# A change to a kernel

A Trainium2 kernel in raw Bass. Each change is traced through the code before it is run; then its result is given, and at the end why.

## The inputs

From the reference program:

~~~python
kernel_name = 'mk_vit_tower_cls_d1_tok_img1024_r4_bb9454'
~~~

The reference program's inputs, by name, type and shape:

~~~text
x: float32 [32, 3, 256, 256]
cls_tok: float32 [1, 1, 256]
L0_tok_scharr: float32 [2, 1, 3, 3]
L0_attn_w_qkv: float32 [256, 768]
L0_attn_b_qkv: float32 [768]
L0_attn_w_out: float32 [256, 256]
L0_attn_b_out: float32 [256]
L0_ffn_clip_x: float32 [1]
L0_ffn_clip_down: float32 [1]
L0_ffn_w_gate: float32 [704, 256]
L0_ffn_w_up: float32 [704, 256]
L0_ffn_w_down: float32 [256, 704]
~~~

## The kernel

This version passes the check below. Parts that the changes do not touch are left out, as marked.

~~~python
import concourse.bass as bass
from concourse import mybir
from contextlib import ExitStack
import numpy as np
B, CH, IMG, D = 32, 3, 256, 256
T = IMG + 1
H, HD = 16, 16
I = 704
P = 128
QT = IMG // P
KC = D // P
KT = 3
KW = P
KFIRST = [0, KW, T - KW]
KEYS = [KW] * KT
Q0 = [0] + [KW * k - 1 for k in range(1, KT)]
QN = [IMG - q for q in Q0]
QAT = [sum(QN[:k]) for k in range(KT)]
QEND = QAT[-1] + QN[-1]
Q_SLOT, K_SLOT = (0, 1, 2, 0, 1, 0), (0, 0, 0, 1, 1, 2)
NS = len(Q_SLOT)
SR = NS * HD
S1, S0 = 0, T
SD = S0 + 1 - (S1 + P + 1)
GB, GR = 8, IMG // 8
GK = GR + 2
GRAY = (0.2989, 0.587, 0.114)
EPS = 1e-5
NEG = -1e30
QMAX = 127.0
MAGIC = 1.5 * 2.0 ** 23
IT = (I + P - 1) // P
IW = [min(P, I - P * k) for k in range(IT)]
TB = 512
NB = B * IMG // TB
C_ID, C_MS, C_SEL = 0, P, 2 * P
C_BAND = C_SEL + 2 * P
C_END = C_BAND + 3 * GR
def gst_row(dx, i):
    return GR * dx + i if i < GR else 3 * GR + 2 * dx + i - GR
# ... lines 41 to 49 left out
    for dy in range(3):
# ... lines 51 to 54 left out
def head_at(i):
    return 8 * (i % 2) + i // 2
def vit_tower(nc, x, cls_tok, scharr, w_qkv, b_qkv, w_out, b_out, clip_x, clip_down,
              w_gate, w_up, w_down, table, out):
    fp32, bf16 = mybir.dt.float32, mybir.dt.bfloat16
    ALU, ACT, AX = mybir.AluOpType, mybir.ActivationFunctionType, mybir.AxisListType
    gray_dram = nc.dram_tensor("gray_dram", [IMG + 2, IMG + 2], fp32, kind="Internal").ap()
    ctx = ExitStack()
    with ctx:
        def sb(name, shape, dt=fp32):
            return ctx.enter_context(nc.sbuf_tensor(name, shape, dt))
        def sem(name):
            return ctx.enter_context(nc.semaphore(name))
# ... lines 68 to 70 left out
        colmax = sb("colmax", [P, B * QT + 1])
        tab = sb("tab", [P, C_END])
        ident = tab[:, C_ID:C_ID + P]
        half = sb("half", [P, QT])
        one = sb("one", [P, P])
        crow = sb("crow", [1, 4, D])
# ... lines 77 to 85 left out
        qpart = qpart_[:, :].rearrange("p (s c t) -> p s c t", s=3, c=KC)
        wgT, wuT = [w[:, 0:KC * I].rearrange("p (c i) -> p c i", c=KC) for w in (kpart_, qpart_)]
        qst_ = sb("qst0", [P, H, IMG], bf16)
        qst = [qst_[0:SR + 2, :, :]]
        wdT = qst_[:, 0:IT, :]
        wsc = [sb("wg_sc", [P, IT]), sb("wu_sc", [P, IT]), sb("wd_sc", [P, KC])]
        winv = [sb("wg_inv", [P, IT]), sb("wu_inv", [P, IT]), sb("wd_inv", [P, KC])]
        sdiag = sb("sdiag", [P, KC, P])
        clip = sb("clip", [P, 2])
        attention = ctx.enter_context(ExitStack())
        def sb(name, shape, dt=fp32):
            return attention.enter_context(nc.sbuf_tensor(name, shape, dt))
        ident_b = sb("ident_b", [P, P], bf16)
        mask_s = sb("mask_s", [P, QT, P], bf16)
        wqkv = sb("wqkv", [P, KC, 3 * D])
        wop = sb("wop", [P, KC, D])
        bo_row = sb("bo_row", [P, D])
        bqk = sb("bqk", [P, 6])
        bq4 = sb("bq4", [P, KC])
        bv_row = sb("bv_row", [P, D])
        taps = sb("taps", [3 * GK, 2, 3])
        cw = sb("cw", [3 * GK, 2, GR])
        ccol = sb("ccol", [P, KC])
        kcls = sb("kcls", [P, 2, KC])
        vcls = sb("vcls", [1, D])
        vlast = sb("vlast", [1, D])
# ... lines 112 to 121 left out
        ve2 = sb("ve2", [P, QT])
        passed = sb("passed", [P, QT])
        tick = sb("tick", [P, 4, QT])
        xhat = sb("xhat", [P, QT, D])
        x2 = sb("x2", [P, QT, D])
        wo = x2
        edge = sb("edge", [P, QT, D])
        xT = sb("xT", [P, KC, T])
        qr = sb("qr", [P, KC, IMG])
        kst = [sb(f"kst{i}", [SR + 2, H, T], bf16) for i in range(2)]
        qst.append(sb("qst1", [SR + 2, H, IMG], bf16))
        vaug = [sb(f"vaug{i}", [P, KT, H, 32]) for i in range(2)]
        mneg = sb("mneg", [P, QT, 2, 2, H // 2])
        mtop = sb("mtop", [P, 2, QT, H // 2], bf16)
        mpart = [sb(f"mpart{i}", [H, IMG], bf16) for i in range(2)]
        prob = sb("prob", [P, 2, 4, 512])
        yun = sb("yun", [P, 4, IMG])
        yn = sb("yn", [P, KC, IMG])
        den = sb("den", [H, IMG])
        def pb(name, shape):
            return attention.enter_context(nc.psum_tensor(name, shape, fp32))
        SX = pb("SX", [P, 2, 512])
        ST = pb("ST", [P, 2, 512])
        G = pb("G", [P, 2, 512])
        M = [pb(f"M{i}", [P, 512]) for i in range(2)]
        s_const = sem("s_const")
        s_wo = sem("s_wo")
        s_zero = sem("s_zero")
        s_init = sem("s_init")
        s_prep = sem("s_prep")
        s_bq4 = sem("s_bq4")
        s_cst = sem("s_cst")
# ... lines 154 to 178 left out
        s_done = sem("s_done")
        max_done = sem("max_done")
        mT_done = sem("mT_done")
        m_top, m_low = sem("m_top"), sem("m_low")
# ... lines 183 to 194 left out
        ln2 = sem("ln2")
        rs2_done = sem("rs2_done")
        x2_step = sem("x2_step")
        LN = 7
        XS = 4
        def wait(eng, s, b, per, k):
            if isinstance(b, int):
                if 0 <= b < B:
                    eng.wait_ge(s, b * per + k)
            else:
                eng.wait_ge(s, b * per + k)
        def wait2(eng, s, b, par, per):
            if not isinstance(b, int):
                eng.wait_ge(s[par], (b - par) * (per // 2) + per)
            elif 0 <= b < B:
                eng.wait_ge(s[par], per * (b // 2 + 1))
        def valid(b):
            return not isinstance(b, int) or 0 <= b < B
        LAST = 6
        HEAD, TAIL = 8, B - 2
        def pipeline(eng, step, head=HEAD, tail=TAIL, end=B + LAST):
            for n in range(head):
                step(n, n % 2)
            with eng.Fori(head // 2, tail // 2) as pair:
                for par in range(2):
                    step(pair * 2 + par, par)
            for n in range(tail, end):
                step(n, n % 2)
        def rows2(b):
            return slice(2 * b, 2 * b + 2) if isinstance(b, int) else bass.ds(b * 2, 2)
        def row_of(b, t):
            return slice(2 * b + t, 2 * b + t + 1) if isinstance(b, int) else bass.ds(b * 2 + t, 1)
# ... lines 227 to 229 left out
        TW = [(w, k) for w in range(2) for k in range(IT)] + [(2, k) for k in range(KC)]
        def w_ready(w, k):
            return w * (1 + 2 * 2 + 2 * IT) + (1 + 2 * 2 if w < 2 else 1 + 2) + 2 * (k + 1)
        W_READY = w_ready(2, KC - 1) + KC
        FIN = B + LAST - 1
        N_CONST, N_WO, N_INIT = 25, 10, 4 + 2 * (2 + KT - 1)
        block = attention.enter_context(nc.Block())
        @block.sync
        def _(sp):
            def const(dst, src, slow=False):
                sp.dma_start(dst, src, allow_slow_non_contiguous=slow).then_inc(s_const, 16)
            const(tab[:, :], table)
# ... lines 242 to 272 left out
            for col in (0, IMG + 1):
                for t in range(QT):
                    sp.dma_start(gray_dram[1 + P * t:1 + P * t + P, col:col + 1],
                                 zero[:, 0:1], allow_slow_non_contiguous=True).then_inc(s_zero, 16)
            sp.wait_ge(s_zero, 16 * 8)
            xv = x.rearrange("b c (t p) w -> b p c t w", p=P)
            def load_x(b, par):
                src = xv[b] if isinstance(b, int) else xv[bass.ds(b, 1)].rearrange("o p c t w -> (o p) c t w")
                for c in range(CH):
                    sp.dma_start(xin[par][:, c, :, :], src[:, c]).then_inc(x_loaded[par], 16)
            load_x(0, 0)
            def max_rows(b, par, half_):
                if valid(b):
                    wait(sp, msplit, b, 2, half_ + 1)
                    for i in range(2):
                        sp.dma_start(qst[par][SR + i:SR + i + 1, 8 * half_:8 * half_ + 8, :],
                                     mpart[half_][8 * i:8 * i + 8, :]).then_inc(m_loaded[half_], 16)
            def step(n, par):
                bW, bC, bP, bS, bT, bO = n - 1, n - 2, n - 3, n - 4, n - 5, n - 6
                odd = 1 - par
                max_rows(bT, odd, 1)
                if valid(bW):
                    wait(sp, gray_step, bW, 2, 2)
                    wait(sp, gst_loaded, bC, 96, 96)
                    for t in range(QT):
                        sp.dma_start(gray_dram[1 + P * t:1 + P * t + P, 1:1 + IMG],
                                     gray[:, t, :]).then_inc(gray_saved, 16)
                if valid(n + 1):
                    wait(sp, gray_step, bW, 2, 2)
                    load_x(n + 1, odd)
                if valid(bW):
                    wait(sp, gray_saved, bW, 32, 32)
                    wait(sp, conv_done, bC, 2, 2)
                    for dx in range(3):
                        for row, k, at in ((0, GR, GR * dx), (GR, 2, 3 * GR + 2 * dx)):
                            src = bass.AP(gray_dram.tensor, dx + row * (IMG + 2),
                                          [[IMG + 2, k], [GR * (IMG + 2), GB], [1, IMG]])
                            sp.dma_start(gst[at:at + k, :, :], src).then_inc(gst_loaded, 16)
                max_rows(bS, par, 0)
                if valid(bS):
                    wait(sp, v_last, bS, 1, 1)
                    wait(sp, pv_done, bT - 1, 4, 4)
                    sp.dma_start(vaug[par][KW - 1:KW, KT - 1, :, 0:HD], vlast[:, :].rearrange("p (h d) -> p h d", d=HD)
                                 ).then_inc(v_placed[par], 16)
                if valid(bP):
                    wait(sp, sT_done, bT, 8, 8)
                    wait(sp, k_low, bP, 1, 1)
                    for s, i in enumerate(K_SLOT):
                        sp.dma_start(kst[odd][s:SR:NS, :, :], kpart[:, i, :, :]).then_inc(kst_loaded[odd], 16)
                if valid(bT):
                    wait(sp, yun_ready, bT, 2, 2)
                    for j in range(4):
                        sp.dma_start(den[4 * j:4 * j + 4, :], yun[32 * j + HD:32 * j + HD + 1, :, :]
                                     ).then_inc(den_moved, 16)
                def query_rows(slots):
                    if valid(bP):
                        for s in slots:
                            sp.dma_start(qst[odd][s:SR:NS, :, :], qpart[:, Q_SLOT[s], :, :]
                                         ).then_inc(qst_loaded[odd], 16)
                wait(sp, q_low, bP, 1, 1)
                query_rows(range(0, 3))
                if valid(bT):
                    wait(sp, den_moved, bT, 64, 64)
                    for j in range(4):
                        sp.dma_start(yun[32 * j + HD:32 * j + 2 * HD, 0:4:2, :], yun[32 * j:32 * j + HD, 1:4:2, :]
                                     ).then_inc(y_moved, 16)
                query_rows(range(3, 6))
                if isinstance(n, int) and n == B + 1:
                    for src, dst in ((w_gate, wraw[0]), (w_up, wraw[1])):
                        sp.dma_start(dst[:, 0:IT - 1, :], src[0:P * (IT - 1)].rearrange("(k p) d -> p k d", p=P)
                                     ).then_inc(w_loaded, 16)
                        sp.dma_start(dst[0:IW[-1], IT - 1, :], src[P * (IT - 1):I]).then_inc(w_loaded, 16)
                if isinstance(n, int) and n == B + 2:
                    sp.dma_start(wraw[2][:, :, :], w_down.rearrange("(k p) i -> p k i", p=P)).then_inc(w_loaded, 16)
                    for i, c in enumerate((clip_x, clip_down)):
                        sp.dma_start(clip[:, i:i + 1], c.rearrange("(o n) -> o n", o=1).broadcast_to([P, 1])
                                     ).then_inc(w_loaded, 16)
            pipeline(sp, step)
        @block.gpsimd
        def _(pool):
            count = [0]
            def fill(dst, value):
                nc.gpsimd.memset(dst, value).then_inc(s_init, 1)
                count[0] += 1
                pool.wait_ge(s_init, count[0])
# ... lines 358 to 366 left out
            pool.wait_ge(s_cst, 3)
            nc.gpsimd.tensor_tensor(cstat[:, 7:8], cstat[:, 7:8], half[0:1, 0:1], ALU.pow).then_inc(s_crs, 1)
            def select(b, g):
                if valid(b):
                    wait(pool, ticked, b - 1, 4, g + 1)
                    wait(pool, exp_done, b, 8, 2 * g + 2)
                    nc.gpsimd.tensor_tensor(tick[:, g, :], half[:, :], half[:, :], ALU.add).then_inc(ticked, 1)
                    p = prob[:, g % 2, :, 0:2 * IMG].rearrange("p j (k q) -> p j k q", k=2)[:, :, :, 0:P - 1]
                    nc.gpsimd.affine_select(p, p, [[0, 4], [-1, 2], [1, P - 1]], ALU.is_ge, 0.0, base=1,
                                            channel_multiplier=-1).then_inc(sel_done, 1)
            def step(n, par):
                bC, bP, bS, bT, bO = n - 2, n - 3, n - 4, n - 5, n - 6
                select(bT, 1)
                if valid(bS):
                    wait(pool, v_first, bS, 2, 1)
                    row = vcls[:, :].rearrange("p (h d) -> p h d", d=HD)
                    unit = one[0:1, 0:HD].rearrange("p (o d) -> p o d", o=1).broadcast_to([1, H, HD])
                    nc.gpsimd.tensor_tensor(vaug[par][0:1, 0, :, 0:HD], row, unit, ALU.mult).then_inc(v_ready, 1)
                if valid(bP):
                    wait(pool, kx_ready, bP, 4, 4)
                    wait(pool, k_low, bP - 1, 1, 1)
                    nc.gpsimd.tensor_tensor(kr[:, :, 1:T], kx[:, :, 1:T], kpart[:, 0, :, 1:T], ALU.subtract
                                            ).then_inc(k_rest, 1)
                select(bT, 2)
                if valid(bP):
                    wait(pool, k_mid, bP, 1, 1)
                    nc.gpsimd.tensor_tensor(kpart[:, 2, :, 1:T], kr[:, :, 1:T], kpart[:, 1, :, 1:T], ALU.subtract
                                            ).then_inc(k_low, 1)
                    wait(pool, qx_ready, bP, 4, 4)
                    wait(pool, q_low, bP - 1, 1, 1)
                    nc.gpsimd.tensor_tensor(qr[:, :, :], qx[:, :, :], qpart[:, 0, :, :], ALU.subtract
                                            ).then_inc(q_rest, 1)
                if valid(bC):
                    wait(pool, ln1, bC, LN, LN)
                    wait(pool, xhat_done, bC - 1, 2, 2)
                    nc.gpsimd.tensor_tensor(rs1[:, :], ve1[:, :], half[:, :], ALU.pow).then_inc(rs1_done, 1)
                select(bT, 3)
                if valid(bP):
                    wait(pool, q_mid, bP, 1, 1)
                    nc.gpsimd.tensor_tensor(qpart[:, 2, :, :], qr[:, :, :], qpart[:, 1, :, :], ALU.subtract
                                            ).then_inc(q_low, 1)
                select(bS, 0)
                if valid(bO):
                    wait(pool, ln2, bO, LN, LN)
                    wait(pool, x2_step, bO - 1, XS, XS)
                    nc.gpsimd.tensor_tensor(rstd2[:, rows2(bO)], ve2[:, :], half[:, :], ALU.pow
                                            ).then_inc(rs2_done, 1)
                if valid(n):
                    wait(pool, gray_scaled, n, 3, 3)
                    wait(pool, gray_saved, n - 1, 32, 32)
                    src = lambda c: xin[par][:, c, :, :]
                    nc.gpsimd.tensor_tensor(gray[:, :, :], src(0), src(1), ALU.add).then_inc(gray_step, 1)
                    wait(pool, gray_step, n, 2, 1)
                    nc.gpsimd.tensor_tensor(gray[:, :, :], gray[:, :, :], src(2), ALU.add).then_inc(gray_step, 1)
            pipeline(pool, step)
        @block.scalar
        def _(act):
            act.wait_ge(s_const, 16 * N_CONST)
            nc.scalar.mul(bq4[:, :], bqk[:, 0:KC], HD ** -0.5).then_inc(s_bq4, 1)
            act.wait_ge(s_bq4, 1)
            act.wait_ge(s_prep, 11)
            def step(n, par):
                bC, bP, bS, bT = n - 2, n - 3, n - 4, n - 5
                def exponential(b, u):
                    if valid(b):
                        g = u // 2
                        wait(act, sT_done, b, 8, u + 1)
                        if u % 2 == 0:
                            if g >= 2:
                                wait(act, pv_done, b, 4, g - 1)
                            else:
                                wait(act, pv_done, b - 1, 4, 3 + g)
                        nc.scalar.activation(prob[:, g % 2, 2 * (u % 2):2 * (u % 2) + 2, 0:QEND],
                                             ST[:, :, 0:QEND], ACT.Exp).then_inc(exp_done, 1)
                def keys(m):
                    if valid(bP):
                        wait(act, k_done, bP, 2, m + 1)
                        if m == 0:
                            wait(act, k_rest, bP - 1, 1, 1)
                            wait2(act, kst_loaded, bP - 1, par, 96)
                        bias = bqk[:, KC + m:KC + m + 1]
                        nc.scalar.activation(kpart[:, 0, m, 1:T], M[m][:, 0:IMG], ACT.Identity, bias=bias
                                             ).then_inc(kx_ready, 1)
                        nc.scalar.activation(kx[:, m, 1:T], M[m][:, 0:IMG], ACT.Identity, bias=bias
                                             ).then_inc(kx_ready, 1)
                def queries(m):
                    if valid(bP):
                        wait(act, q_done, bP, 2, m + 1)
                        if m == 0:
                            wait(act, q_rest, bP - 1, 1, 1)
                            wait2(act, qst_loaded, bP - 1, par, 96)
                        nc.scalar.activation(qpart[:, 0, m, :], M[0][:, 0:IMG], ACT.Identity,
                                             bias=bq4[:, m:m + 1], scale=HD ** -0.5).then_inc(qx_ready, 1)
                        nc.scalar.activation(qx[:, m, :], M[0][:, 0:IMG], ACT.Identity,
                                             bias=bq4[:, m:m + 1], scale=HD ** -0.5).then_inc(qx_ready, 1)
                def absolute(t):
                    if valid(bC):
                        wait(act, conv_done, bC, 2, t + 1)
                        if t == 0:
                            wait(act, ln1, bC - 1, LN, 1)
                        nc.scalar.activation(habs[:, t, :, :], M[1][:, :].rearrange("p (f w) -> p f w", f=2),
                                             ACT.Abs, scale=0.5).then_inc(abs_done, 1)
                def unnormalised(k):
                    if valid(bT):
                        wait(act, pv_done, bT, 4, 2 * k + 2)
                        if k == 0:
                            wait(act, yn_done, bT - 1, 1, 1)
                        nc.scalar.copy(yun[:, 2 * k:2 * k + 2, :], G[:, k, :].rearrange("p (g t) -> p g t", g=2)
                                       ).then_inc(yun_ready, 1)
# ... lines 476 to 511 left out
            for i, (w, k) in enumerate(TW):
                act.wait_ge(w_pe, i + 1)
                if w < 2:
                    dst = (wgT, wuT)[w][:, :, P * k:P * k + IW[k]]
                    nc.scalar.activation(dst, SX[:, i % 2, 0:2 * P].rearrange("p (c i) -> p c i", c=KC)[:, :, 0:IW[k]],
                                         ACT.Copy, bias=-MAGIC).then_inc(w_copied, 1)
                else:
                    src = (SX, ST)[k]
                    nc.scalar.activation(wdT[:, 0:4, P * k:P * k + P],
                                         src[:, 0, :].rearrange("p (i o) -> p i o", o=P), ACT.Copy, bias=-MAGIC)
                    nc.scalar.activation(wdT[:, 4, P * k:P * k + P], src[:, 1, 0:P], ACT.Copy, bias=-MAGIC)
                    nc.scalar.activation(wdT[0:IW[-1], 5, P * k:P * k + P], src[0:IW[-1], 1, P:2 * P],
                                         ACT.Copy, bias=-MAGIC).then_inc(w_copied, 1)
        @block.vector
        def _(dve):
            dve.wait_ge(s_const, 16 * N_CONST)
            dve.wait_ge(s_init, N_INIT)
            wqk_raw = habs[:, :, :, :].rearrange("p t f w -> p t (f w)")
            for c in range(KC):
                for m in range(2 * KC):
                    last = nc.vector.tensor_copy(
                        wqkv[:, c, P * m:P * m + P].rearrange("p (d h) -> p d h", d=HD),
                        wqk_raw[:, c, P * m:P * m + P].rearrange("p (h d) -> p d h", d=HD))
            last.then_inc(s_prep, 1)
            nc.vector.tensor_copy(ident_b[:, :], ident).then_inc(s_prep, 1)
            for t in range(QT):
                nc.vector.tensor_copy(mask_s[:, t, :], tab[:, C_MS:C_MS + P]).then_inc(s_prep, 1)
            for f in range(2):
                for dy in range(3):
                    band = tab[0:3 * GK, C_BAND + GR * dy:C_BAND + GR * dy + GR]
                    dve.wait_ge(s_prep, 4 + 3 * f + dy)
                    if dy == 0:
                        nc.vector.tensor_scalar(cw[:, f, :], band, taps[:, f, dy:dy + 1], None, ALU.mult
                                                ).then_inc(s_prep, 1)
                    else:
                        nc.vector.scalar_tensor_tensor(cw[:, f, :], band, taps[:, f, dy:dy + 1], cw[:, f, :],
                                                       ALU.mult, ALU.add).then_inc(s_prep, 1)
            nc.vector.bn_stats(cstat[:, 0:6], crow[:, 0, :]).then_inc(s_cst, 1)
            dve.wait_ge(s_cst, 1)
            nc.vector.bn_aggr(cstat[:, 6:8], cstat[:, 0:6]).then_inc(s_cst, 1)
            dve.wait_ge(s_cst, 2)
            nc.vector.tensor_scalar(cstat[:, 7:8], cstat[:, 7:8], EPS, None, ALU.add).then_inc(s_cst, 1)
            dve.wait_ge(s_crs, 1)
            nc.vector.tensor_scalar(crow[:, 1, :], crow[:, 0, :], cstat[:, 6:7], cstat[:, 7:8],
                                    ALU.subtract, ALU.mult).then_inc(s_cst, 1)
            dve.wait_ge(s_cpe, 1)
            nc.vector.tensor_copy(xT[:, :, 0], G[:, 0, 0:KC]).then_inc(s_cst, 1)
            dve.wait_ge(s_cpe, 2)
            nc.vector.tensor_tensor(ccol[:, :], G[:, 0, 4:4 + KC], bqk[:, 2 * KC:3 * KC], ALU.add).then_inc(s_cst, 1)
            nc.vector.tensor_tensor(kcls[:, 0, :], G[:, 0, 8:8 + KC], bqk[:, KC:2 * KC], ALU.add).then_inc(s_kcls, 1)
            nc.vector.tensor_tensor(vcls[:, :], G[0:1, 1, D:2 * D], bv_row[0:1, :], ALU.add).then_inc(s_kcls, 1)
            dve.wait_ge(s_kcls, 2)
            nc.vector.tensor_copy(kpart[:, 0, :, 0], kcls[:, 0, :]).then_inc(s_kcls, 1)
# ... lines 565 to 569 left out
            nc.vector.tensor_tensor(kpart[:, 2, :, 0], kcls[:, 1, :], kpart[:, 1, :, 0], ALU.subtract
                                    ).then_inc(s_prep, 1)
            dve.wait_ge(s_cpe, 3)
            nc.vector.tensor_tensor(crow[:, 3, :], G[0:1, 1, 0:D], crow[:, 2, :], ALU.add).then_inc(s_cst, 1)
            dve.wait_ge(s_cst, 7)
            nc.vector.tensor_tensor(crow[:, 3, :], crow[:, 3, :], crow[:, 0, :], ALU.add).then_inc(s_cst, 1)
            dve.wait_ge(s_cst, 8)
            nc.vector.bn_stats(cstat[:, 0:6], crow[:, 3, :]).then_inc(s_cst, 1)
            dve.wait_ge(s_cst, 9)
            nc.vector.bn_aggr(cstat[:, 6:8], cstat[:, 0:6]).then_inc(s_cst, 4)
            def maxima(b, u):
                if valid(b):
                    wait(dve, s_done, b, 8, u + 1)
                    if u == 0:
                        wait(dve, mT_done, b - 1, 2, 2)
                    at = slice(2 * (u % 4), 2 * (u % 4) + 2)
                    nc.vector.tensor_reduce(mneg[:, 0, u // 4, 0, at], SX[:, :, S0:S0 + P + 1], AX.X, ALU.max,
                                            negate=True)
                    nc.vector.tensor_reduce(mneg[:, 1, u // 4, 0, at], SX[:, :, S1:S1 + T], AX.X, ALU.max,
                                            negate=True).then_inc(max_done, 1)
                    if u % 4 == 3:
                        m = mneg[:, :, u // 4, 0, :]
                        wait(dve, max_done, b, 8, u + 1)
                        nc.vector.tensor_copy(mtop[:, u // 4, :, :], m).then_inc(m_top, 1)
                        wait(dve, m_top, b, 2, u // 4 + 1)
                        nc.vector.tensor_tensor(mneg[:, :, u // 4, 1, :], m, mtop[:, u // 4, :, :], ALU.subtract
                                                ).then_inc(m_low, 1)
            def split(b, half_):
                if valid(b):
                    wait(dve, mT_done, b, 2, half_ + 1)
                    wait(dve, m_loaded[half_], b - 1, 32, 32)
                    nc.vector.tensor_copy(mpart[half_][:, :], M[1][0:H, 0:IMG]).then_inc(msplit, 1)
            bo2 = bo_row[:, :].rearrange("p (o d) -> p o d", o=1).broadcast_to([P, QT, D])
            def stats(b, rows, s, st, ag, var, ve, free, bias=None):
                wait(dve, s, b, LN, 1)
                if bias is None:
                    nc.vector.tensor_copy(passed[:, :], half[:, :])
                for t in range(QT):
                    nc.vector.bn_stats(st[:, t, :], rows(t)).then_inc(s, 1)
                wait(dve, s, b, LN, 3)
                if bias is not None:
                    nc.vector.tensor_tensor(h2[:, rows2(b), :], edge[:, :, :], bias, ALU.add)
                else:
                    nc.vector.tensor_copy(passed[:, :], half[:, :])
                for t in range(QT):
                    nc.vector.bn_aggr(ag(t), st[:, t, :]).then_inc(s, 1)
                wait(dve, s, b, LN, 5)
                free()
                nc.vector.tensor_scalar(ve[:, :], var, EPS, None, ALU.add).then_inc(s, 2)
            w_steps = [0]
            def go(ins):
                ins.then_inc(w_step, 1)
                w_steps[0] += 1
                dve.wait_ge(w_step, w_steps[0])
            def quantise(w):
                n = IT - 1 if w < 2 else KC
                if w < 2:
                    nc.vector.tensor_reduce(wsc[w][0:IW[-1], n:n + 1], wraw[w][0:IW[-1], n, :], AX.X, ALU.max,
                                            apply_absolute_value=True)
                go(nc.vector.tensor_reduce(wsc[w][:, 0:n], wraw[w][:, 0:n, :], AX.X, ALU.max,
# ... lines 630 to 643 left out
            def step(n, par):
# ... lines 645 to 673 left out
                if valid(bC):
                    wait(dve, rs1_done, bC, 1, 1)
                    wait(dve, xT_done, bC - 1, 1, 1)
                    for t in range(QT):
                        nc.vector.tensor_scalar(xhat[:, t, :], edge[:, t, :], ag1[:, t, 0:1], rs1[:, t:t + 1],
                                                ALU.subtract, ALU.mult).then_inc(xhat_done, 1)
                maxima(bS, 5)
                if valid(bO):
# ... lines 682 to 689 left out
                if valid(bP):
# ... lines 691 to 693 left out
                    wait2(dve, v_placed, bP - 1, par, 16)
                    nc.vector.tensor_tensor(vlast[:, :], M[1][0:1, 0:D], bv_row[0:1, :], ALU.add).then_inc(v_last, 1)
                    for k in range(QT):
                        nc.vector.tensor_tensor(va[:, k, :, 0:HD],
                                                M[1][:, D * k:D * k + D].rearrange("p (h d) -> p h d", d=HD),
                                                bv_row[:, :].rearrange("p (h d) -> p h d", d=HD), ALU.add
                                                ).then_inc(v_first, 1)
                maxima(bS, 7)
                if valid(bO):
                    wait(dve, rs2_done, bO, 1, 1)
                    for t in range(QT):
                        nc.vector.tensor_scalar(x2[:, t, :], h2[:, row_of(bO, t), :].rearrange("p o d -> p (o d)"),
                                                ag2[:, t, 0:1], rstd2[:, row_of(bO, t)],
                                                ALU.subtract, ALU.mult).then_inc(x2_step, 1)
                    wait(dve, x2_step, bO, XS, 2)
                    nc.vector.tensor_reduce(colmax[:, rows2(bO)], x2[:, :, :], AX.X, ALU.max,
                                            apply_absolute_value=True)
                    nc.vector.tensor_copy(mean2[:, rows2(bO)], ag2[:, :, 0]).then_inc(x2_step, 2)
                if isinstance(n, int) and n == FIN - 1:
                    dve.wait_ge(w_loaded, 16 * 7)
                    quantise(0)
            pipeline(dve, step)
        @block.tensor
        def _(pe):
            mm = nc.tensor.matmul
            pe.wait_ge(s_const, 16 * N_CONST)
            pe.wait_ge(s_wo, 16 * N_WO)
            pe.wait_ge(s_init, N_INIT)
            pe.wait_ge(s_prep, 10)
            pe.wait_ge(s_cst, 4)
            for c in range(KC):
                last = mm(G[:, 0, c:c + 1], crow[:, 1, P * c:P * c + P], one[0:1, 0:1], start=True, stop=True)
            last.then_inc(s_cpe, 1)
            pe.wait_ge(s_cst, 5)
            for m in range(KC):
                for c in range(KC):
                    mm(G[:, 0, 4 + m:5 + m], wqkv[:, c, 2 * D + P * m:2 * D + P * m + P], xT[:, c, 0:1],
                       start=c == 0, stop=c == KC - 1)
            for m in range(KC):
                for c in range(KC):
                    mm(G[:, 0, 8 + m:9 + m], wqkv[:, c, D + P * m:D + P * m + P], xT[:, c, 0:1],
                       start=c == 0, stop=c == KC - 1)
            for c in range(KC):
                last = mm(G[0:1, 1, D:2 * D], xT[:, c, 0:1], wqkv[:, c, 2 * D:3 * D], start=c == 0, stop=c == KC - 1)
            last.then_inc(s_cpe, 1)
            pe.wait_ge(s_cst, 6)
            pe.wait_ge(s_kcls, 2)
            for m in range(KC):
                last = mm(G[0:1, 1, 0:D], ccol[:, m:m + 1], wo[:, m, :], start=m == 0, stop=m == KC - 1)
            last.then_inc(s_cpe, 1)
            pe.wait_ge(s_cst, 8)
            pe.wait_ge(s_prep, 11)
            def turn(tiles):
                for i in tiles:
                    w, k = TW[i]
                    pe.wait_ge(w_step, w_ready(w, k))
                    if i >= 2:
                        pe.wait_ge(w_copied, i - 1)
                    if w < 2:
                        for c in range(KC):
                            last = nc.tensor.transpose(SX[:, i % 2, P * c:P * c + IW[k]],
                                                       wraw[w][0:IW[k], k, P * c:P * c + P], ident[0:IW[k], 0:IW[k]])
                    else:
                        if k == 0:
                            pe.wait_ge(w_copied, i)
                        for j in range(IT):
                            last = nc.tensor.transpose((SX, ST)[k][0:IW[j], j // 4, P * (j % 4):P * (j % 4) + P],
                                                       wraw[w][:, k, P * j:P * j + IW[j]], ident)
                    last.then_inc(w_pe, 1)
            def step(n, par):
                bC, bP, bS, bT, bO = n - 2, n - 3, n - 4, n - 5, n - 6
                odd = 1 - par
                ends = isinstance(n, int)
                def scores(u):
                    if valid(bS):
                        if u >= 1:
                            wait(pe, max_done, bS, 8, u)
                        else:
                            wait(pe, max_done, bS - 1, 8, 8)
                            wait2(pe, kst_loaded, bS, par, 96)
                            wait2(pe, qst_loaded, bS, par, 96)
                        for r in range(2):
                            for t, at, k in ((1, S1, T), (0, S0, P + 1)):
                                mm(SX[:, r, at:at + k], qst[par][0:SR, 2 * u + r, P * t:P * t + P],
                                   kst[par][0:SR, 2 * u + r, 0:k], start=t == 1, stop=False)
                            o = SX[:, r, S1 + P + 1:S1 + P + 1 + 2 * SD].rearrange("p (t k) -> p t k", t=2)[:, :, 0:P]
                            last = mm(o, ident_b[:, :], mask_s[:, :, :], start=False, stop=True)
                        last.then_inc(s_done, 1)
                def scores_t(b, par_, u):
                    if valid(b):
                        if u >= 1:
                            wait(pe, exp_done, b, 8, u)
                        else:
                            wait(pe, exp_done, b - 1, 8, 8)
                        if u % 4 == 0:
                            wait(pe, m_loaded[u // 4], b, 32, 32)
                        for r in range(2):
                            i = 2 * u + r
                            for k in range(KT):
                                last = mm(ST[0:KEYS[k], r, QAT[k]:QAT[k] + QN[k]],
                                          kst[par_][:, i, KFIRST[k]:KFIRST[k] + KEYS[k]], qst[par_][:, i, Q0[k]:IMG],
                                          start=True, stop=True)
                        last.then_inc(sT_done, 1)
                def outputs(b, par_, g):
                    if valid(b):
# ... lines 799 to 807 left out
                        for k in range(KT):
                            for j in range(4):
                                o = G[32 * j:32 * j + 32, g // 2, IMG * (g % 2) + Q0[k]:IMG * (g % 2) + IMG]
                                last = mm(o, vaug[par_][0:KEYS[k], k, head_at(4 * g + j), :],
                                          prob[0:KEYS[k], g % 2, j, QAT[k]:QAT[k] + QN[k]],
                                          start=k == 0, stop=k == KT - 1)
# ... lines 814 to 831 left out
                def keys(m):
                    if valid(bP):
                        if m == 0:
                            wait(pe, xT_ready, bP, 1, 1)
                        else:
                            wait(pe, abs_done, bC, 2, 1)
                            if ends:
                                wait(pe, msplit, bT, 2, 2)
                        for c in range(KC):
                            last = mm(M[m][:, 0:IMG], wqkv[:, c, D + P * m:D + P * m + P], xT[:, c, 1:T],
                                      start=c == 0, stop=c == KC - 1)
                        last.then_inc(k_done, 1)
                def queries(m):
                    if valid(bP):
                        if m == 0:
                            wait(pe, kx_ready, bP, 4, 2)
                        else:
                            wait(pe, qx_ready, bP, 4, 2)
                        for c in range(KC):
                            last = mm(M[0][:, 0:IMG], wqkv[:, c, P * m:P * m + P], xT[:, c, 1:T],
                                      start=c == 0, stop=c == KC - 1)
                        last.then_inc(q_done, 1)
                def values():
                    if valid(bP):
                        wait(pe, msplit, bS, 2, 1)
                        if ends:
                            wait(pe, abs_done, bC, 2, 2)
                        for k in range(QT):
                            for c in range(KC):
                                last = mm(M[1][:, D * k:D * k + D], xT[:, c, P * k:P * k + P], wqkv[:, c, 2 * D:3 * D],
                                          start=c == 0, stop=c == KC - 1)
                        last.then_inc(v_done, 1)
# ... lines 864 to 879 left out
                def spread_rec():
                    if valid(bO):
                        wait(pe, rec_done, bO, 1, 1)
                        wait(pe, yun_ready, bO, 2, 2)
                        for c in range(KC):
                            last = mm(G[:, 1, IMG * c:IMG * c + IMG], tab[0:H, C_SEL + P * c:C_SEL + P * c + P],
                                      den[:, :], start=True, stop=True)
                        last.then_inc(rec_spread, 1)
                def project(t):
                    if valid(bO):
                        if t == 0:
                            wait(pe, yn_done, bO, 1, 1)
                            wait(pe, qx_ready, bP, 4, 4)
                            if ends:
                                wait(pe, ln2, bO - 1, LN, 1)
                        for c in range(KC):
                            last = mm(M[0][:, D * t:D * t + D], yn[:, c, P * t:P * t + P], wop[:, c, :],
                                      start=c == 0, stop=c == KC - 1)
                        if t == QT - 1:
                            last.then_inc(out_done, 1)
                def transposes():
                    if valid(bC):
                        wait(pe, xhat_done, bC, 2, 2)
                        wait(pe, ln2, bO, LN, 1)
                        if ends:
                            wait(pe, qx_ready, bP, 4, 4)
                        for c in range(KC):
                            for t in range(QT):
                                last = nc.tensor.transpose(M[0][:, IMG * c + P * t:IMG * c + P * t + P],
                                                           xhat[:, t, P * c:P * c + P], ident)
                        last.then_inc(xT_done, 1)
# ... lines 911 to 948 left out
        def sb(name, shape, dt=fp32):
            return ctx.enter_context(nc.sbuf_tensor(name, shape, dt))
        h_dram = nc.dram_tensor("h_dram", [NB, P, IT, TB], fp32, kind="Internal").ap()
        TT = TB // P
        NR = NB - 4
# ... lines 954 to 961 left out
        NC = B
# ... lines 963 to 975 left out
        XP = ctx.enter_context(nc.psum_tensor("XP", [P, 2, 512], fp32))
        GU = [ctx.enter_context(nc.psum_tensor(f"GU{i}", [P, 2, 512], fp32)) for i in range(3)]
# ... lines 978 to 995 left out
        def waitb(eng, s, b, per, k):
            if not isinstance(b, int) or 0 <= b < NB:
                eng.wait_ge(s, b * per + k)
        def on(b):
            return not isinstance(b, int) or 0 <= b < NB
        def pipe(eng, step):
            pipeline(eng, step, 4, NR + 2, NB + 2)
        def pipe2(eng, step):
            pipeline(eng, step, NB - NR + 2, NB - 2, NB + 2)
        def at2(m):
            return (m + NR) % NB if isinstance(m, int) else m - (NB - NR)
        def h_of(b, par):
            return hkept[b - NR] if isinstance(b, int) and b >= NR else hb[par]
        def parts(b):
            d = h_dram[b] if isinstance(b, int) else h_dram[bass.ds(b, 1)].rearrange("o p k t -> (o p) k t")
            return (d[:, 0:IT - 1, :], slice(0, P), slice(0, IT - 1)), \
                (d[0:IW[-1], IT - 1:IT, :], slice(0, IW[-1]), slice(IT - 1, IT))
        def tile_of(b, t, w):
            return slice((b * TT + t) * w, (b * TT + t + 1) * w) if isinstance(b, int) else \
                bass.ds((b * TT + t) * w, w)
# ... lines 1016 to 1019 left out
            def save(n, par):
                b = n - 2
                if on(b) and h_of(b, par) is hb[par]:
                    waitb(sp, prod_done, b, IT, IT)
                    for d, ps, ks in parts(b):
                        sp.dma_start(d, hb[par][ps, ks, :]).then_inc(h_saved[par], 16)
# ... lines 1026 to 1029 left out
            def fetch(m, par):
                if on(m) and not (isinstance(m, int) and m < NB - NR):
                    if not (isinstance(m, int) and m < NB - NR + 2):
                        waitb(sp, hq_ready, m - 2, 1, 1)
                    for d, ps, ks in parts(at2(m)):
                        sp.dma_start(hb[par][ps, ks, :], d).then_inc(h_loaded[par], 16)
# ... lines 1036 to 1057 left out
        def _(pool):
            pool.wait_ge(c_step, 5)
            nc.gpsimd.tensor_tensor(cst2[:, 7:8], cst2[:, 7:8], half[0:NC, 0:1], ALU.pow).then_inc(c_pool, 1)
            pool.wait_ge(c_step, 9)
            nc.gpsimd.partition_all_reduce(gmx[:, 0:1], amx[:, 0:1], P, bass.bass_isa.ReduceOp.max).then_inc(c_pool, 1)
            pool.wait_ge(c_step, 17)
            nc.gpsimd.partition_all_reduce(gmx[:, 1:2], amx[:, 1:2], P, bass.bass_isa.ReduceOp.max).then_inc(c_pool, 1)
            def add(n, par):
                if on(n - 2):
                    b = at2(n - 2)
                    waitb(pool, oscaled, n - 2, 2, 2)
                    o = oy[par][:, :, :].rearrange("p t d -> p (t d)")
                    rows = slice(b * TT * D, (b + 1) * TT * D) if isinstance(b, int) else \
                        bass.ds(b * (TT * D), TT * D)
                    nc.gpsimd.tensor_tensor(o, o, h2f[:, rows], ALU.add).then_inc(oy_ready, 1)
            pipe2(pool, add)
        @block.scalar
# ... lines 1075 to 1113 left out
            def second(n, par):
                m = n - 1
                if on(m):
                    h = h_of(at2(m), 1 - par)
                    waitb(act, hscaled, m, IT + 1, IT + 1)
                    waitb(act, down_done, m - 2, 2, 2)
                    nc.scalar.activation(hq[1 - par][:, 0:IT - 1, :], h[:, 0:IT - 1, :], ACT.Copy, bias=-MAGIC)
                    nc.scalar.activation(hq[1 - par][0:IW[-1], IT - 1, :], h[0:IW[-1], IT - 1, :],
                                         ACT.Copy, bias=-MAGIC).then_inc(hq_ready, 1)
            pipe2(act, second)
        @block.vector
        def _(dve):
            steps = {w_step: W_READY, c_step: 0}
            def go(s, ins):
                ins.then_inc(s, 1)
                steps[s] += 1
                dve.wait_ge(s, steps[s])
# ... lines 1131 to 1171 left out
            def first(n, par):
                b = n - 2
                if on(b):
                    h = h_of(b, par)
                    for k in range(IT):
# ... lines 1177 to 1182 left out
                        nc.vector.tensor_tensor(h[0:IW[k], k, :], silu[0:IW[k], k % 2, :],
                                                GU[k % 3][0:IW[k], 1, :], ALU.mult).then_inc(prod_done, 1)
                if on(n):
                    waitb(dve, xnorm, n, TT, TT)
                    nc.vector.tensor_scalar(xn[par][:, :, :], xn[par][:, :, :], ainv[:, 0:1], MAGIC,
                                            ALU.mult, ALU.add).then_inc(xquant, 1)
                    waitb(dve, xquant, n, 2, 1)
                    nc.vector.tensor_scalar(xn[par][:, :, :], xn[par][:, :, :], MAGIC + QMAX, MAGIC - QMAX - 1,
                                            ALU.min, ALU.max).then_inc(xquant, 1)
                if on(b):
                    waitb(dve, prod_done, b, IT, IT)
# ... lines 1194 to 1196 left out
                    nc.vector.tensor_reduce(pmax[:, at, 0:IT - 1], h[:, 0:IT - 1, :], AX.X,
                                            ALU.max, apply_absolute_value=True).then_inc(pmax_done, 1)
            pipe(dve, first)
            dve.wait_ge(pmax_done, NB)
# ... lines 1201 to 1223 left out
            def second(n, par):
# ... lines 1225 to 1240 left out
                if on(m):
# ... lines 1242 to 1245 left out
                    for i in range(2):
                        waitb(dve, down_done, m, 2, i + 1)
                        nc.vector.tensor_tensor(oy[par][:, 2 * i:2 * i + 2, :],
                                                GU[i][:, par, :].rearrange("p (t d) -> p t d", t=2),
                                                sd_row2[:, :, :], ALU.mult).then_inc(oscaled, 1)
            sd_row2 = sd_row[:, :].rearrange("p (o d) -> p o d", o=1).broadcast_to([P, 2, D])
            pipe2(dve, second)
        @block.tensor
        def _(pe):
            mm = nc.tensor.matmul
            mm(GU[2][0:NC, 0, 0:D], one[0:1, 0:NC], crow[0:1, 3, :], start=True, stop=True).then_inc(c_pe, 1)
            for k in range(KC):
                last = mm(GU[2][:, 1, P * k:P * k + P], one[:, :], sdiag[:, k, :], start=True, stop=True)
# ... lines 1259 to 1264 left out
            def gate_up(k, g, u, x):
                for o, w in ((g, wgT), (u, wuT)):
                    for c in range(KC):
                        last = mm(o, w[:, c, P * k:P * k + IW[k]], x[:, c, :], start=c == 0, stop=c == KC - 1)
                return last
# ... lines 1270 to 1297 left out
            def second(n, par):
                b = n - 2
                if on(b):
                    waitb(pe, hq_ready, b, 1, 1)
                    for i in range(2):
                        waitb(pe, oscaled, b - 2, 2, i + 1)
                        for t in range(2):
                            for k in range(IT):
                                tok = P * (2 * i + t)
                                last = mm(GU[i][:, par, D * t:D * t + D], hq[par][0:IW[k], k, tok:tok + P],
                                          wdT[0:IW[k], k, :], start=k == 0, stop=k == IT - 1)
                        last.then_inc(down_done, 1)
            pipe2(pe, second)
def kernel(x, cls_tok, L0_tok_scharr, L0_attn_w_qkv, L0_attn_b_qkv, L0_attn_w_out, L0_attn_b_out,
# ... lines 1312 to 1319 left out
    args = [nc.dram_tensor(name, a.shape, mybir.dt.from_np(a.dtype), kind="ExternalInput").ap()
            for name, a in arrays.items()]
    result = nc.dram_tensor("result", (B, T, D), mybir.dt.float32, kind="ExternalOutput").ap()
# ... lines 1323 to 1325 left out
~~~

## The check

Each version is built for the chip and then run in the instruction-level simulator with its race detector on. The run must end, and the outputs must be finite and agree with the reference within bounds. A version can fail by a data race, a semaphore race, a deadlock, NaN or inf, wrong values, a read of memory that it has not written, or a refusal by the build. The simulator fills memory that was never written with NaN and refuses most reads of bytes that still belong to an earlier tile.

## Change 1, to the kernel above

~~~diff
--- before.py
+++ after.py
@@ -95,8 +95,8 @@
         attention = ctx.enter_context(ExitStack())
         def sb(name, shape, dt=fp32):
             return attention.enter_context(nc.sbuf_tensor(name, shape, dt))
-        ident_b = sb("ident_b", [P, P], bf16)
-        mask_s = sb("mask_s", [P, QT, P], bf16)
+        mask_s = sb("mask_s", [P, T])
+        shown = sb("shown", [P, 2, 2, T], bf16)
         wqkv = sb("wqkv", [P, KC, 3 * D])
         wop = sb("wop", [P, KC, D])
         bo_row = sb("bo_row", [P, D])
@@ -132,6 +132,7 @@
         qst.append(sb("qst1", [SR + 2, H, IMG], bf16))
         vaug = [sb(f"vaug{i}", [P, KT, H, 32]) for i in range(2)]
         mneg = sb("mneg", [P, QT, 2, 2, H // 2])
+        mmax = sb("mmax", [P, QT, 2, H // 2])
         mtop = sb("mtop", [P, 2, QT, H // 2], bf16)
         mpart = [sb(f"mpart{i}", [H, IMG], bf16) for i in range(2)]
         prob = sb("prob", [P, 2, 4, 512])
@@ -424,7 +425,7 @@
             act.wait_ge(s_const, 16 * N_CONST)
             nc.scalar.mul(bq4[:, :], bqk[:, 0:KC], HD ** -0.5).then_inc(s_bq4, 1)
             act.wait_ge(s_bq4, 1)
-            act.wait_ge(s_prep, 11)
+            act.wait_ge(s_prep, 10)
             def step(n, par):
                 bC, bP, bS, bT = n - 2, n - 3, n - 4, n - 5
                 def exponential(b, u):
@@ -533,13 +534,12 @@
                         wqkv[:, c, P * m:P * m + P].rearrange("p (d h) -> p d h", d=HD),
                         wqk_raw[:, c, P * m:P * m + P].rearrange("p (h d) -> p d h", d=HD))
             last.then_inc(s_prep, 1)
-            nc.vector.tensor_copy(ident_b[:, :], ident).then_inc(s_prep, 1)
-            for t in range(QT):
-                nc.vector.tensor_copy(mask_s[:, t, :], tab[:, C_MS:C_MS + P]).then_inc(s_prep, 1)
+            nc.vector.memset(mask_s[:, 0:P + 1], 0.0).then_inc(s_prep, 1)
+            nc.vector.tensor_copy(mask_s[:, P + 1:T], tab[:, C_MS:C_MS + P]).then_inc(s_prep, 1)
             for f in range(2):
                 for dy in range(3):
                     band = tab[0:3 * GK, C_BAND + GR * dy:C_BAND + GR * dy + GR]
-                    dve.wait_ge(s_prep, 4 + 3 * f + dy)
+                    dve.wait_ge(s_prep, 3 + 3 * f + dy)
                     if dy == 0:
                         nc.vector.tensor_scalar(cw[:, f, :], band, taps[:, f, dy:dy + 1], None, ALU.mult
                                                 ).then_inc(s_prep, 1)
@@ -582,16 +582,21 @@
                     wait(dve, s_done, b, 8, u + 1)
                     if u == 0:
                         wait(dve, mT_done, b - 1, 2, 2)
-                    at = slice(2 * (u % 4), 2 * (u % 4) + 2)
-                    nc.vector.tensor_reduce(mneg[:, 0, u // 4, 0, at], SX[:, :, S0:S0 + P + 1], AX.X, ALU.max,
-                                            negate=True)
-                    nc.vector.tensor_reduce(mneg[:, 1, u // 4, 0, at], SX[:, :, S1:S1 + T], AX.X, ALU.max,
-                                            negate=True).then_inc(max_done, 1)
+                    nc.vector.tensor_copy(passed[:, :], half[:, :])
+                    for r in range(2):
+                        i = 2 * (u % 4) + r
+                        for t, at, k in ((0, S0, P + 1), (1, S1, T)):
+                            last = nc.vector.tensor_tensor_reduce(
+                                shown[:, r, t, 0:k], SX[:, r, at:at + k], mask_s[:, T - k:T], 1.0, NEG,
+                                ALU.add, ALU.max, mmax[:, t, u // 4, i:i + 1])
+                    last.then_inc(max_done, 1)
                     if u % 4 == 3:
                         m = mneg[:, :, u // 4, 0, :]
                         wait(dve, max_done, b, 8, u + 1)
+                        nc.vector.tensor_scalar(m, mmax[:, :, u // 4, :], -1.0, None, ALU.mult).then_inc(m_top, 1)
+                        wait(dve, m_top, b, 4, 2 * (u // 4) + 1)
                         nc.vector.tensor_copy(mtop[:, u // 4, :, :], m).then_inc(m_top, 1)
-                        wait(dve, m_top, b, 2, u // 4 + 1)
+                        wait(dve, m_top, b, 4, 2 * (u // 4) + 2)
                         nc.vector.tensor_tensor(mneg[:, :, u // 4, 1, :], m, mtop[:, u // 4, :, :], ALU.subtract
                                                 ).then_inc(m_low, 1)
             def split(b, half_):
@@ -719,7 +724,7 @@
             pe.wait_ge(s_const, 16 * N_CONST)
             pe.wait_ge(s_wo, 16 * N_WO)
             pe.wait_ge(s_init, N_INIT)
-            pe.wait_ge(s_prep, 10)
+            pe.wait_ge(s_prep, 9)
             pe.wait_ge(s_cst, 4)
             for c in range(KC):
                 last = mm(G[:, 0, c:c + 1], crow[:, 1, P * c:P * c + P], one[0:1, 0:1], start=True, stop=True)
@@ -742,7 +747,7 @@
                 last = mm(G[0:1, 1, 0:D], ccol[:, m:m + 1], wo[:, m, :], start=m == 0, stop=m == KC - 1)
             last.then_inc(s_cpe, 1)
             pe.wait_ge(s_cst, 8)
-            pe.wait_ge(s_prep, 11)
+            pe.wait_ge(s_prep, 10)
             def turn(tiles):
                 for i in tiles:
                     w, k = TW[i]
@@ -774,10 +779,8 @@
                             wait2(pe, qst_loaded, bS, par, 96)
                         for r in range(2):
                             for t, at, k in ((1, S1, T), (0, S0, P + 1)):
-                                mm(SX[:, r, at:at + k], qst[par][0:SR, 2 * u + r, P * t:P * t + P],
-                                   kst[par][0:SR, 2 * u + r, 0:k], start=t == 1, stop=False)
-                            o = SX[:, r, S1 + P + 1:S1 + P + 1 + 2 * SD].rearrange("p (t k) -> p t k", t=2)[:, :, 0:P]
-                            last = mm(o, ident_b[:, :], mask_s[:, :, :], start=False, stop=True)
+                                last = mm(SX[:, r, at:at + k], qst[par][0:SR, 2 * u + r, P * t:P * t + P],
+                                          kst[par][0:SR, 2 * u + r, 0:k], start=True, stop=True)
                         last.then_inc(s_done, 1)
                 def scores_t(b, par_, u):
                     if valid(b):
~~~

### Trace

1. Hunks in order.
   - Buffers: `ident_b` is dropped. `mask_s` becomes fp32 `[P, T]`. `shown`, bf16 `[P, 2, 2, T]`, is added.
   - `mmax`, fp32 `[P, 2, 2, 8]`, is added.
   - Scalar start wait on `s_prep`: 11 to 10.
   - Vector setup: two increments instead of three, and the `cw` waits go down by one.
   - `maxima`: two `tensor_reduce` become a copy to `passed` and four `tensor_tensor_reduce` into `mmax`. A `tensor_scalar` writes `m`. `m_top` counts 4 per image.
   - Tensor start waits on `s_prep`: 10 to 9 and 11 to 10.
   - `scores`: the mask matmul goes, and both score matmuls get `start=True, stop=True`.

2. Does the `s_prep` arithmetic hold? `last.then_inc(s_prep, 1)` gives 1, the memset 2, the mask copy 3. For f=0 the waits are 3, 4, 5; each is met by the instruction just before, and the count reaches 6. For f=1 the waits are 6, 7, 8 and the count ends at 9. The printed `kpart[:, 2, :, 0]` write gives 10. In the old code the same sum is 1+1+2+6+1 = 11, so no unseen increment is needed. The tensor engine waits for 9, then 10; the scalar engine waits for 10. All are reachable. The left-out setup lines could hold another `s_prep` wait, and nothing printed shows one.

3. Is the mask still over the right columns? S1 = 0, S0 = 257 and SD = 129. The old matmul added the 128-wide mask at columns 129..256 (t=1, keys 129..256) and 258..385 (t=0, keys 1..128). The new `mask_s` is zero in 0..128 and the table mask in 129..256. For t=1, k = 257 and `mask_s[:, 0:257]` masks keys 129..256. For t=0, k = 129 and `mask_s[:, 128:257]` is one zero for key 0, then the mask for keys 1..128. Both match.

4. Are `mask_s` bytes written and finished before the first read? The memset covers 0:129 and the copy 129:257, so all 257 columns are covered. The `dve.wait_ge(s_prep, 3)` at f=0, dy=0 orders both before `maxima`, which is on the same engine.

5. Can two `start=True` matmuls share a bank? For each r the t=1 output fills columns 0..256 and the t=0 output 257..385 of one 2 KiB bank. The Trainium skill's PSUM page says `first_mm` clears the written bits of the whole bank but not the data. No later matmul accumulates there, so the t=1 scores survive. The reads `SX[:, r, 0:257]` and `SX[:, r, 257:386]` touch only written columns. The added starts lose nothing.

6. Is there a bank conflict or overwrite on SX? `last.then_inc(s_done, 1)` sits on the r=1, t=0 matmul; matmuls complete in program order, per the skill's tensor-engine page. The vector engine waits `s_done` ≥ 8b+u+1 before reading. `scores(u+1)` waits `max_done` ≥ 8b+u+1, attached to the fourth reduce. For u=0 the wait is for 8 of the previous image. The banks therefore alternate cleanly, on first, middle and last images alike.

7. Is the new instruction legal? Its inputs are one PSUM tensor and one SBUF tensor, so the rule of at most one PSUM tensor input is met. Shapes are `[P, 129]` or `[P, 257]` on `out`, `in0` and `in1`. The accumulator output is `[P, 1]` fp32 in SBUF. Scale 1.0, seed NEG, add then max fit a masked maximum. Could the bf16 `shown` trip a low-precision check? The fold is a max and its destination `mmax` is fp32; `shown` is only the elementwise output. The Trainium skill does not say more on this instruction, so a small build risk stays.

8. Is `mmax` complete at its read? At u=3, i has run over 0,1 / 2,3 / 4,5 / 6,7 for both t in half 0; at u=7 the same in half 1. `wait(dve, max_done, b, 8, u + 1)` stands between the reduces and `tensor_scalar(m, mmax[:, :, u // 4, :], ...)`. Both operands are `[P, 2, 8]`. Multiplying by -1.0 replaces `negate=True`.

9. Do the `m_top` waits match? Image 0: at u=3 the `tensor_scalar` gives 1, wait 4·0+1; the copy gives 2, wait 2. At u=7 they give 3 and 4, with waits 3 and 4. Image 15 starts at 60: 61, 62, 63, 64. Image 31 ends at 128. Every wait equals the preceding increment on the same engine, so `m` and `mtop` are finished before they are read. Part of `turn_max` is left out; a wait there on the old `m_top` scale cannot be excluded, though the final operand is announced by `m_low`, which keeps 2 per image.

10. Write after read: `m` is now written at u=3 and u=7 instead of at every u. The wait on `mT_done` of the previous image at u=0 still precedes it. `mmax` half 0 of image b+1 is rewritten after image b's `tensor_scalar` was waited for through `m_top`. `shown` is rewritten at the next u after an `s_done` that followed `max_done`. Closed by the waits of step 6.

11. Does the added write of `passed` collide? `stats` also writes it on the vector queue; its value is never read in the printed lines. Successive `maxima` copies are separated by the `max_done` to `s_done` round trip. After the second copy in `stats` come the `bn_aggr` increments and `wait(dve, s, b, LN, 5)`. From a `maxima` copy to the next `stats` copy, the order rests on the same strict FIFO queue, and the first `wait(dve, s, b, LN, 1)` may add one. Both accesses are same-engine writes of the same bytes with no reader, which leaves only a slight doubt.

12. Numerics: if the reduce rounded its maximum through bf16, would outputs change? `m` is only the shift inside the exponent, split into a bf16 top and a remainder, and the same shift enters numerator and `den`. A small error in it cancels. A fully finite mask with seed -1e30 gives no inf.

13. Space: removed are 256 + 512 = 768 bytes per partition. Added are 1028 + 2056 + 128 = 3212. Growth is 2444 bytes. Several allocations and aliases are left out, so the total cannot be formed. The code reuses storage heavily (`wo = x2`, `wgT` on `kpart_`, `h2` near 64 KiB), so the budget is probably tight and a refusal is conceivable.

14. Removed block: the mask matmul carried the `stop` and the last increment; both moved to the t=0 matmul. No wait went with it. `ident_b` and the 3-D `mask_s` have no printed reader left.

15. Weighing: no certain fault is found. The riskiest new access is the read of `mmax` by `tensor_scalar`, closed by `wait(dve, max_done, b, 8, u + 1)`. The residual risks are the SBUF total and the builder's view of the reduce (a refusal), then `passed`. The forecast is a pass.

Verdict before the run: it passes the check (chance of passing: 76 in 100).

### Result

The version failed with a data race.

~~~text
RaceCondition: Single-core race (core 0)
WRITE(passed) without proper synchronization with prior op WRITE(passed) which is DVE instruction #308, but this WRITE is only synchronized with DVE instructions through #307.
Prior Instruction I-2622 : DVE TensorCopy wait:S[s_done]>=23 out=[dt.float32@passed_set:[[2, 128], [1, 2]]] in=[dt.float32@half_set:[[2, 128], [1, 2]]] 
Current Instruction I-2628 : DVE TensorCopy wait:S[ln2]>=1 out=[dt.float32@passed_set:[[2, 128], [1, 2]]] in=[dt.float32@half_set:[[2, 128], [1, 2]]] 
~~~

## Trying a fix

Step 11 names this pair: I-2622 is the `maxima` copy of image 2, u=6 (`s_done`>=23), I-2628 the first `stats` copy (`ln2`>=1). Queue order leaves #308 unwaited; synchronisation reaches only #307. Writing unused `shown` columns 255 and 256 of r=0, t=0 separates the copies without space or another wait.

~~~diff
--- before.py
+++ after.py
@@ -583,5 +583,5 @@
                     if u == 0:
                         wait(dve, mT_done, b - 1, 2, 2)
-                    nc.vector.tensor_copy(passed[:, :], half[:, :])
+                    nc.vector.tensor_copy(shown[:, 0, 0, T - QT:T], half[:, :])
                     for r in range(2):
                         i = 2 * (u % 4) + r
~~~

`passed` is again written by `stats` alone. For t=0 the reduce fills `shown` columns 0..128, so columns 255 and 256 meet no reduce output. The next `maxima` copy follows `s_done`, which follows `max_done` on the last reduce, so its own rewrite is ordered. No byte and no count is added. What remains is a later fault that this race hid, such as an unseen `m_top` wait or the precision of the maximum. Chance of passing: 83 in 100.

The patched version passed the check.

The run confirms that the race on `passed` is gone and that the unseen `m_top` waits and the maximum's precision, which the forecast feared, do not fail this check; the patched version was not run on a chip. The patch cures the overlap of bytes and adds no wait. It gives up two spare columns of `shown`. A `max_done` wait before the `stats` copy would be another place to mend.

## Why change 1 failed

The rule is the race detector's: a second vector-engine write of the same bytes needs a wait or an explicit drain that covers the first, and queue order on that engine does not count. In the printed lines of the passing kernel only `stats` wrote `passed`, and its bn_stats and bn_aggr increments with the waits for LN 3 and 5 separated its copies.

A chip would likely not be harmed: both copies store the same `half`, and no printed line reads `passed`.

The trace in hindsight. Step 11 reached the right pair and then left it as a slight doubt: "the order rests on the same strict FIFO queue, and the first `wait(dve, s, b, LN, 1)` may add one". It assumed that queue order might satisfy the race detector, and that having no reader makes a write after a write nearly harmless to it. Neither was checked.

The code argues against the first. The vector block waits on its own semaphores in many places, for example `wait(dve, m_top, b, 4, 2 * (u // 4) + 1)` right after the increment. The Trainium skill's VectorE page also warns that the DRAIN does not make a same-engine read-after-write safe; that rule is about a read, not about two writes.

Asking which wait in `stats` follows an increment issued after the `maxima` copy would have shown none on `max_done` before its first copy, and left only the `ln2` tick. The message shows that the wait for this tick does not help: it brings the synchronisation only through #307, one instruction short of the `maxima` copy. The call of `stats` stands in left-out lines, so that it comes after the copy of u=6 is known from the message alone. Step 11 was right about successive `maxima` copies. Step 15 then ranked `mmax` above `passed`, which was the wrong order. The counts of steps 2, 9 and 13 hold.

To carry over. When a change adds a vector-engine write to a buffer that another routine on the vector engine already writes, find an explicit drain between the two writes, or the semaphore increment, on the first write or on a later compute instruction of that engine, that the second write, or an instruction before it on its queue, waits for, directly or through another engine. For two vector-engine writes of the same bytes, queue order and equal values do not satisfy this race detector.
